# A change to a kernel

A Trainium2 kernel in raw Bass. Each change is traced through the code before it is run; then its result is given, and at the end why.

## The inputs

From the reference program:

~~~python
kernel_name = 'mk_metaformer_d1_conv_nchw128_b10ce7'
~~~

The reference program's inputs, by name, type and shape:

~~~text
x: float32 [2, 128, 64, 64]
L0_conv_b1_offw: float32 [2, 128, 1, 1]
L0_conv_b1_offb: float32 [2]
L0_conv_b1_modw: float32 [1, 128, 1, 1]
L0_conv_b1_modb: float32 [1]
L0_conv_b1_regw: float32 [256, 128, 1, 1]
L0_conv_b1_gng: float32 [256]
L0_conv_b1_gnb: float32 [256]
L0_conv_b2_offw: float32 [2, 128, 1, 1]
L0_conv_b2_offb: float32 [2]
L0_conv_b2_modw: float32 [1, 128, 1, 1]
L0_conv_b2_modb: float32 [1]
L0_conv_b2_regw: float32 [256, 128, 1, 1]
L0_conv_b2_gng: float32 [256]
L0_conv_b2_gnb: float32 [256]
L0_conv_b3_offw: float32 [18, 128, 3, 3]
L0_conv_b3_offb: float32 [18]
L0_conv_b3_modw: float32 [9, 128, 3, 3]
L0_conv_b3_modb: float32 [9]
L0_conv_b3_regw: float32 [256, 128, 3, 3]
L0_conv_b3_gng: float32 [256]
L0_conv_b3_gnb: float32 [256]
L0_conv_b4_offw: float32 [98, 128, 7, 7]
L0_conv_b4_offb: float32 [98]
L0_conv_b4_modw: float32 [49, 128, 7, 7]
L0_conv_b4_modb: float32 [49]
L0_conv_b4_regw: float32 [256, 128, 7, 7]
L0_conv_b4_gng: float32 [256]
L0_conv_b4_gnb: float32 [256]
L0_conv_pool_w: float32 [256, 128, 1, 1]
L0_conv_pool_gng: float32 [256]
L0_conv_pool_gnb: float32 [256]
L0_conv_fuse_w: float32 [128, 1280, 1, 1]
L0_conv_fuse_gng: float32 [128]
L0_conv_fuse_gnb: float32 [128]
L0_ffn_sigma: float32 [16]
L0_ffn_phi: float32 [4096, 16]
L0_ffn_M_u: float32 [4, 3, 128, 128]
L0_ffn_M_phi_plus: float32 [4, 16, 128, 128]
L0_ffn_M_phi_minus: float32 [4, 16, 128, 128]
L0_ffn_log_weights: float32 [4]
L0_ffn_gumbel: float32 [4]
~~~

## The kernel

This version passes the check below. Parts that the changes do not touch are left out, as marked.

~~~python
import concourse.bass as bass
from concourse import mybir
from contextlib import ExitStack
B, C, H, W = 2, 128, 64, 64
# ... lines 5 to 11 stand in the diff
TS = H + 3
TROWS = TS * TS
CH = 512
GI = HW // CH
XR = 2 * HP + 28
HR = CH // W + 2 * PAD
NG = B * GI
RING = 6
KF = 16
HALF = HW // 2
SEG = 4
S = 16
NB = HALF // S
NF = NB
KC = 4
FG = 8
SLOTS = 2 * FG
NI = B * NF // FG
ROWS = 6 * S
EX = 2 * S + 1
NFC = 2 * (NBR + 1)
F32 = mybir.dt.float32
F32R = mybir.dt.float32r
I32 = mybir.dt.int32
ALU = mybir.AluOpType
ACT = mybir.ActivationFunctionType
AX = mybir.AxisListType
class Steps:
    def __init__(self, eng, sem, base=0):
        self.eng, self.sem, self.base, self.n = eng, sem, base, 0
    def then(self, ins):
        self.n += 1
        ins.then_inc(self.sem, 1)
        self.eng.wait_ge(self.sem, self.base + self.n)
def flat(ap):
    n = len(ap.shape) - 1
    names = " ".join("abcdef"[:n])
    return ap.rearrange(f"p {names} -> p ({names})")
def stage_normalise(nc, x, table, ident, eps6, xsum, xn_dram, w_om, wom):
    ctx = ExitStack()
    with ctx:
        sb = lambda name, shape, dt=F32: ctx.enter_context(nc.sbuf_tensor(name, shape, dt))
        sem = lambda name: ctx.enter_context(nc.semaphore(name))
        LNB = 4
        xg = [sb(f"xg{h}", [C, CH]) for h in range(LNB)]
# ... lines 57 to 63 left out
        ps_x = [ctx.enter_context(nc.psum_tensor(f"ps_x{h}", [128, 4, C], F32)) for h in range(LNB)]
        ps_n = [ctx.enter_context(nc.psum_tensor(f"ps_n{h}", [128, CH], F32)) for h in range(LNB)]
# ... lines 66 to 87 left out
        def _(pool):
            for h in range(LNB):
                pool.dma_start(xg[h][:, :], x[0, :, h * CH:h * CH + CH]).then_inc(x_loaded[h], 16)
            pool.memset(zero[:], 0.0).then_inc(zero_set, 1)
            pool.memset(xnpad[:], 0.0).then_inc(pad_zeroed, 1)
            with pool.Fori(1, NK) as k:
                for h in range(LNB):
                    pool.wait_ge(x_turned, k * LNB + h + 1)
                    pool.sem_inc(gate, 1)
                    pool.dma_start(xg[h][:, :], x[bass.ds(k // IK, 1), :, bass.ds((k % IK) * (LNB * CH) + h * CH, CH)]
                                   .rearrange("b c n -> (b c) n")).then_inc(x_loaded[h], 16)
        @block.sync
        def _(sp):
# ... lines 101 to 112 left out
            with sp.Fori(0, B) as b:
                with sp.Fori(0, IK) as i:
                    for h in range(LNB):
                        sp.wait_ge(xn_ready, (b * IK + i) * LNB + h + 1 + LNB)
                        for half in range(2):
                            src = xn[h][64 * half:64 * half + 64, :, :]
                            for slot, (dy, dx) in enumerate(((0, 0), (0, 1), (1, 0), (1, 1))):
                                y0 = b * TS + i * (8 * LNB) + (h * 8 + half + 2 - dy)
                                dst = tab2[bass.ds(y0, 4, step=2), 2 - dx:2 - dx + W, slot * C:(slot + 1) * C]
# ... lines 122 to 170 left out
        def _(act):
            act.sem_inc(xn_copied, LNB)
            act.wait_ge(pad_zeroed, 1)
            act.sem_inc(gate, 1)
            with act.Fori(0, B) as b:
                with act.Fori(0, IK) as i:
                    k = b * IK + i
                    for h in range(LNB):
                        act.wait_ge(var_ready, k * LNB + h + 1)
                        nc.scalar.activation(sd[h][:, :], mv[h][:, :, 1], ACT.Sqrt, bias=eps6[:, 0:1])\
                            .then_inc(sd_ready, 1)
                    for h in range(LNB):
                        act.wait_ge(xn_turned, k * LNB + h + 1 + LNB)
                        act.sem_inc(gate, 1)
                        nc.scalar.activation(
                            xnpad[:, bass.ds(b * HP + i * (8 * LNB) + h * 8 + PAD, 8), PAD:PAD + W],
                            ps_n[h][:, :].rearrange("p (y x) -> p y x", x=W), ACT.Copy).then_inc(xn_copied, 1)
            act.wait_ge(xn_copied, NG + LNB)
            act.dma_start(xn_dram, xnpad[:]).then_inc(xn_stored, 16)
            act.wait_ge(xn_stored, 16)
def stage_branches(nc, xn_dram, table, wom, base_om, bias_om, row_off, img_off, regw, ident, y_dram, ystats):
    ctx = ExitStack()
    with ctx:
        sb = lambda name, shape, dt=F32: ctx.enter_context(nc.sbuf_tensor(name, shape, dt))
        sem = lambda name: ctx.enter_context(nc.semaphore(name))
        pair = lambda name: [sem(f"{name}{h}") for h in range(2)]
        base = sb("base", [128, 3, TAPS])
        rowt = sb("rowt", [128, (NG + 1) * 4])
        imgt = sb("imgt", [128, (NG + 1) * 4])
        win = sb("win", [C, 7, HR, W])
        P = sb("P", [128, 3, TAPS])
        sg = sb("sg", [128, TAPS])
        pi = sb("pi", [128, 2, TAPS], I32)
        fl = sb("fl", [128, 2, TAPS])
        gt = sb("gt", [128, 2, TAPS])
        fr = sb("fr", [128, 2, TAPS])
        a = sb("a", [128, 2, TAPS])
        rowf = a[:, 0, :]
        idx_next = sb("idx_next", [128, TAPS, 4], I32)
        wts_next = sb("wts_next", [128, TAPS, 4, 2, 2])
        R = sb("R", [C, TAPS, O])
        idx = sb("idx", [128, TAPS, 4], I32)
        wts = sb("wts", [128, TAPS * 16])
        G = [sb(f"G{s}", [128, 4, 4 * C]) for s in range(RING)]
# ... lines 215 to 222 stand in the diff
        base_ready = sem("base_ready")
        win_loaded = sem("win_loaded")
        om_done = sem("om_done")
        om_read = sem("om_read")
        mod_ready = sem("mod_ready")
        sig_ready = sem("sig_ready")
        sig_used = sem("sig_used")
        step = sem("om_step")
        offsets_ready = sem("offsets_ready")
        handed = pair("handed")
        r_loaded = sem("r_loaded")
        gathered = [sem(f"gathered{s}") for s in range(RING)]
        first_corner = sem("first_corner")
        corner = sem("corner")
        blended = sem("blended")
        turned = sem("turned")
        copied = sem("copied")
        summed = sem("summed")
        evacuated = sem("evacuated")
        measured = sem("measured")
        stored = [sem(f"y_stored{h}") for h in range(3)]
        gate = sem("c_gate")
        SPLIT = TAPS // 2
        parts = ((0, SPLIT), (SPLIT, TAPS))
        TILE_STEPS = 11
        WINDOW_STEP = 4 * TILE_STEPS + 4
        block = ctx.enter_context(nc.Block())
        ends = [t0 + n for t0, n in BRANCHES]
        centre = 24
# ... lines 252 to 260 stand in the diff
            sp.dma_start(P[:], bias_om.rearrange("(a k) t -> a k t", a=1).to_broadcast([128, 3, TAPS]))\
                .then_inc(params, 16)
            sp.dma_start(rowt[:], row_off).then_inc(params, 16)
            sp.dma_start(imgt[:], img_off).then_inc(params, 16)
            for h in range(3):
                sp.sem_inc(stored[h], 16)
            def load_window(n, kx):
                row = n * (CH // W) + (n >> 3) * (2 * PAD)
                rows = xn_dram[:, 0:HR, kx:kx + W] if isinstance(n, int) and n == 0 else \
                    xn_dram[:, bass.ds(row, HR), kx:kx + W]
                sp.dma_start(win[:, kx, :, :], rows).then_inc(win_loaded, 16)
            def hand(u):
                lo, hi = parts[u]
                sp.dma_start(idx[:, lo:hi, :], idx_next[:, lo:hi, :]).then_inc(handed[u], 16)
                sp.dma_start(wts[:, 16 * lo:16 * hi], flat(wts_next[:])[:, 16 * lo:16 * hi]).then_inc(handed[u], 16)
            def store(g, br):
                sp.wait_ge(evacuated, g * NBR + (br + 3))
                sp.dma_start(y_dram[bass.ds(g, 1), br, :, :, :].rearrange("g h p n -> (g p) h n"),
                             yb[YB[br]][:, :, :]).then_inc(stored[YB[br]], 16)
            for kx in range(7):
                load_window(0, kx)
            sp.dma_start(R[:], regw).then_inc(r_loaded, 16)
            sp.wait_ge(offsets_ready, 1)
            for u in range(2):
                hand(u)
            for kx in range(7):
                load_window(1, kx)
            with sp.Fori(0, NG) as g:
                sp.wait_ge(offsets_ready, g + 2)
                for u in range(2):
                    sp.wait_ge(blended, g * TAPS + parts[u][1] + RING)
                    hand(u)
                    for kx in range(6) if u == 0 else (6,):
                        if u == 0:
# ... lines 295 to 303 stand in the diff
                sp.wait_ge(handed[h], 32 * (NG + 1))
            sp.wait_ge(win_loaded, 7 * 16 * (NG + 2))
        @block.gpsimd
        def _(pool):
            with pool.Fori(0, NG) as g:
                for k in range(TAPS):
                    if k in (0, SPLIT):
                        pool.wait_ge(handed[k // SPLIT], g * 32 + 32)
                        pool.sem_inc(gate, 1)
                    pool.wait_ge(blended, g * TAPS + k + 1)
                    pool.sem_inc(gate, 1)
                    for j in range(4):
                        pool.indirect_dma_start(G[k % RING][:, j, :], None, table,
                                                bass.IndirectOffsetOnAxis(ap=idx[:, k, j:j + 1], axis=0))\
                            .then_inc(gathered[k % RING], 16)
        def groups(eng, body, rows, weights, after):
            for j in range(4):
                rows(0, j)
                weights(0, j)
            eng.sem_inc(gate, 1)
            with eng.Fori(0, NG) as g:
                eng.wait_ge(handed[0], g * 32 + 32)
                eng.sem_inc(gate, 1)
                for lo, hi, tr, tw in ((0, 2, 0, None), (2, 3, None, 0), (3, 4, 1, None), (4, 5, None, 1), (5, 6, 2, None),
                                       (6, 7, None, 2), (7, 8, 3, 3), (8, 9, None, None)):
                    if lo == 5:
# ... lines 330 to 345 stand in the diff
            def rows(n, j):
                m = n * 4 + j
                act.wait_ge(mod_ready, m + 1)
                act.wait_ge(sig_used, m + 1)
                nc.scalar.activation(sg[:, :], P[:, 2, :], ACT.Sigmoid).then_inc(sig_ready, 1)
            def weights(n, j):
                pass
# ... lines 353 to 362 stand in the diff
                n = g * TAPS + q * RING + i
# ... lines 364 to 384 stand in the diff
            dve.sem_inc(blended, RING)
            dve.sem_inc(measured, 2)
            dve.sem_inc(sig_used, 1)
            dve.wait_ge(params, 64)
            nc.vector.tensor_tensor(base[:], base[:], P[:], ALU.add).then_inc(base_ready, 1)
            dve.wait_ge(base_ready, 1)
            ROW_STEPS, WEIGHT_STEPS = 10, 4
            PER = ROW_STEPS + WEIGHT_STEPS
            def rows(n, j):
                m = n * 4 + j
                st = Steps(dve, step, m * PER)
                dve.wait_ge(om_done, m + 1)
                st.then(nc.vector.tensor_tensor(P[:], ps_o[j % 2][:, :, 0:TAPS], base[:], ALU.add))
                dve.sem_inc(om_read, 1)
                dve.sem_inc(mod_ready, 1)
                col = lambda t: t[:, m:m + 1] if isinstance(m, int) else t[:, bass.ds(m, 1)]
                st.then(nc.vector.tensor_scalar(P[:, 0, :], P[:, 0, :], col(rowt), 0.0, ALU.add, ALU.max))
                st.then(nc.vector.tensor_scalar(P[:, 0:2, :], P[:, 0:2, :], 0.0, float(H + 2), ALU.max, ALU.min))
                st.then(nc.vector.tensor_copy(pi[:], P[:, 0:2, :]))
                st.then(nc.vector.tensor_copy(fl[:], pi[:]))
                st.then(nc.vector.tensor_tensor(gt[:], fl[:], P[:, 0:2, :], ALU.is_gt))
                st.then(nc.vector.tensor_tensor(fl[:], fl[:], gt[:], ALU.subtract))
                st.then(nc.vector.tensor_tensor(fr[:], P[:, 0:2, :], fl[:], ALU.subtract))
                st.then(nc.vector.scalar_tensor_tensor(rowf, fl[:, 0, :], float(TS), fl[:, 1, :], ALU.mult, ALU.add))
                if j == 0 and not isinstance(n, int):
                    for u in range(2):
                        dve.wait_ge(handed[u], n * 32)
                st.then(nc.vector.tensor_scalar(idx_next[:, :, j], rowf, col(imgt), None, ALU.add))
                assert st.n == ROW_STEPS
            def weights(n, j):
                m = n * 4 + j
                st = Steps(dve, step, m * PER + ROW_STEPS)
                dve.wait_ge(sig_ready, m + 1)
                st.then(nc.vector.scalar_tensor_tensor(a[:, 1, :], sg[:], 2.0, fr[:, 0, :], ALU.mult, ALU.mult))
                st.then(nc.vector.scalar_tensor_tensor(a[:, 0, :], sg[:], 2.0, a[:, 1, :], ALU.mult, ALU.subtract))
                dve.sem_inc(sig_used, 1)
                for r in range(2):
                    last = nc.vector.tensor_tensor(wts_next[:, :, j, r, 1], a[:, r, :], fr[:, 1, :], ALU.mult)
                st.then(last)
                for r in range(2):
                    last = nc.vector.tensor_tensor(wts_next[:, :, j, r, 0], a[:, r, :], wts_next[:, :, j, r, 1],
                                                   ALU.subtract)
                st.then(last)
# ... lines 428 to 446 stand in the diff
                    dve.sem_inc(gate, 1)
                    for half in range(2):
                        last = nc.vector.bn_stats(ystats[:, 2 * br + half, bass.ds(g * 6, 6)],
                                                  yb[YB[br]][:, half, :])
                    last.then_inc(measured, 1)
            groups(dve, body, rows, weights, after)
            dve.wait_ge(measured, NBR * NG + 2)
        @block.tensor
        def _(pe):
            pe.sem_inc(turned, 3)
            pe.sem_inc(summed, 2)
            pe.sem_inc(om_read, 2)
            def convolve(n, j, lo, hi):
                m = n * 4 + j
                if lo == 0:
                    if j == 0:
                        pe.wait_ge(win_loaded, n * 112 + 112)
                    pe.wait_ge(om_read, m + 1)
                for t in conv_taps[lo:hi]:
                    ky, kx = divmod(t, 7)
                    last = nc.tensor.matmul(ps_o[j % 2][:, :, 0:columns(t)],
                                            win[:, kx, 2 * j + ky:2 * j + ky + 2, :].rearrange("c y x -> c (y x)"),
                                            wom[:, t, :, 0:columns(t)], start=(t == centre), stop=(t == conv_taps[-1]),
                                            skip_group_check=True)
                if hi == 49:
                    last.then_inc(om_done, 1)
            for j in range(4):
                convolve(0, j, 0, 49)
            pe.wait_ge(r_loaded, 16)
            with pe.Fori(0, NG) as g:
                def turn(k):
                    pe.wait_ge(blended, g * TAPS + k + 1 + RING)
                    for j in range(4):
                        last = nc.tensor.transpose(ps_t[k % 2][:, 128 * j:128 * j + 128], acc[k % 3][:, j, :], ident[:, :])
                    last.then_inc(turned, 1)
                def contract(k):
                    br = [k < e for e in ends].index(True)
# ... lines 484 to 497 stand in the diff
                        share = lambda i: 49 * i // (TILE_STEPS - 1)
                        convolve(g + 1, j, share(i - 1), share(i))
                contract(TAPS - 1)
def group_affine(dve, act_sem, st, sq, var, sd, a, b, gm, gamma, beta, ready, nc):
    st.then(nc.vector.tensor_tensor(sq, gm[:, 0, :], gm[:, 0, :], ALU.mult))
    st.then(nc.vector.tensor_tensor(var, gm[:, 1, :], sq, ALU.subtract))
    st.then(nc.vector.tensor_scalar(var, var, 0.0, None, ALU.max))
    dve.sem_inc(ready, 1)
    dve.wait_ge(act_sem, 1)
    st.then(nc.vector.reciprocal(sd, sd))
    st.then(nc.vector.tensor_tensor(a, gamma, sd, ALU.mult))
    st.then(nc.vector.tensor_tensor(b, gm[:, 0, :], a, ALU.mult))
    st.then(nc.vector.tensor_tensor(b, beta, b, ALU.subtract))
def stage_fuse(nc, y_dram, ystats, xsum, pool_w, fuse_w, gnp, gnf, blk16, blk8, eps5, fu, fa, fb):
    ctx = ExitStack()
    with ctx:
        sb = lambda name, shape, dt=F32: ctx.enter_context(nc.sbuf_tensor(name, shape, dt))
        sem = lambda name: ctx.enter_context(nc.semaphore(name))
        pw = sb("pw", [C, O])
        fw = sb("fw", [128, NFC, C])
        gp = sb("gp", [128, 2, B, NFC])
        gf = sb("gf", [C, 2, B])
        mv = sb("mv", [128, B, 2 * NBR, 2])
        me = sb("me", [128, 2, B * NFC])
        gm = sb("gm", [128, 2, B * NFC])
        sq = sb("sq", [128, B * NFC])
        var = sb("var", [128, B * NFC])
        sd = sb("sd", [128, B * NFC])
        ya = sb("ya", [128, B * NFC])
        ybb = sb("ybb", [128, B * NFC])
        xmean = sb("xmean", [C, B])
        y5 = sb("y5", [128, B, 2])
        z5 = sb("z5", [128, 2, B])
        bias5 = sb("bias5", [C, B])
        YR = 4
        yin = [sb(f"yin{h}", [128, 2 * NBR, CH]) for h in range(YR)]
        fstats = sb("fstats", [C, NG * 6])
        fmv = sb("fmv", [C, B, 2])
        fme = sb("fme", [C, 2, B])
        fgm = sb("fgm", [C, 2, B])
        fsq = sb("fsq", [C, B])
        fvar = sb("fvar", [C, B])
        fsd = sb("fsd", [C, B])
        ps_s = ctx.enter_context(nc.psum_tensor("ps_s", [128, 2, 64], F32))
        ps_f = [ctx.enter_context(nc.psum_tensor(f"ps_f{h}", [C, CH], F32)) for h in range(YR)]
# ... lines 543 to 567 left out
        def _(sp):
            sp.dma_start(pw[:], pool_w).then_inc(params, 16)
            sp.dma_start(fw[:], fuse_w).then_inc(params, 16)
            sp.dma_start(gp[:], gnp).then_inc(params, 16)
            sp.dma_start(gf[:], gnf).then_inc(params, 16)
            with sp.Fori(0, NG // YR) as i:
                for h in range(YR):
                    sp.wait_ge(fused, i * YR + h + 1)
                    sp.dma_start(yin[h][:], y_dram[bass.ds(i * YR + h, 1), :, :, :, :]
                                 .rearrange("g b h p n -> (g p) (b h) n")).then_inc(y_loaded[h], 16)
        @block.tensor
        def _(pe):
# ... lines 580 to 582 left out
            for half in range(2):
                last = nc.tensor.matmul(ps_s[:, half, 0:B], pw[:, 128 * half:128 * half + 128], xmean[:, :],
# ... lines 585 to 590 left out
            for half in range(2):
                last = nc.tensor.matmul(ps_s[:, 1, 0:B], fw[:, 2 * NBR + half, :], z5[:, half, :],
                                        start=(half == 0), stop=(half == 1))
            last.then_inc(b5_summed, 1)
            with pe.Fori(0, NG // YR) as i:
                for h in range(YR):
                    pe.wait_ge(z_ready, i * YR + h + 1)
                    pe.wait_ge(fu_ready, i * YR + h + 1)
                    for n in range(2 * NBR):
                        last = nc.tensor.matmul(ps_f[h][:, :], fw[:, n, :], yin[h][:, n, :],
                                                start=(n == 0), stop=(n == 2 * NBR - 1))
# ... lines 602 to 605 left out
        def _(act):
# ... lines 607 to 612 left out
            with act.Fori(0, B) as b:
                with act.Fori(0, GI // YR) as i:
                    k = b * (GI // YR) + i
                    def copy_out(h):
                        act.wait_ge(fused, k * YR + h + 1 + YR)
                        act.sem_inc(gate, 1)
                        nc.scalar.activation(fu[:, bass.ds(b * HW + i * (YR * CH) + h * CH, CH)], ps_f[h][:, :],
                                             ACT.Identity, bias=bias5[:, bass.ds(b, 1)]).then_inc(fu_ready, 1)
                    for h in range(YR):
                        act.wait_ge(y_loaded[h], k * 16 + 16)
                        act.sem_inc(gate, 1)
                        for n in range(2 * NBR):
                            last = nc.scalar.activation(yin[h][:, n, :], yin[h][:, n, :], ACT.Relu,
                                                        bias=ybb[:, bass.ds(b * NFC + n, 1)],
                                                        scale=ya[:, bass.ds(b * NFC + n, 1)])
# ... lines 628 to 634 left out
        def _(dve):
            st = Steps(dve, step)
            nc.vector.tensor_scalar(xmean[:], xsum[:], 1.0 / HW, None, ALU.mult).then_inc(xm_ready, 1)
            for b in range(B):
                for n in range(2 * NBR):
                    last = nc.vector.bn_aggr(mv[:, b, n, :], ystats[:, n, b * GI * 6:(b + 1) * GI * 6])
            st.then(last)
            m0, m1 = view(me[:, 0, :])[:, :, 0:2 * NBR], view(me[:, 1, :])[:, :, 0:2 * NBR]
# ... lines 643 to 647 left out
            nc.vector.tensor_copy(view(me[:, 0, :])[:, :, 2 * NBR:], y5[:])
            nc.vector.tensor_tensor(view(me[:, 1, :])[:, :, 2 * NBR:], y5[:], y5[:], ALU.mult).then_inc(me_ready, 1)
# ... lines 650 to 656 left out
            st.then(nc.vector.tensor_tensor(z5v, y5[:], view(ya[:])[:, :, 2 * NBR:], ALU.mult))
            st.then(nc.vector.tensor_tensor(z5v, z5v, view(ybb[:])[:, :, 2 * NBR:], ALU.add))
# ... lines 659 to 661 left out
            with dve.Fori(0, NG // YR) as i:
                for h in range(YR):
                    dve.wait_ge(fu_ready, i * YR + h + 1 + YR)
                    dve.sem_inc(gate, 1)
                    nc.vector.bn_stats(fstats[:, bass.ds(i * (6 * YR) + h * 6, 6)],
                                       fu[:, bass.ds(i * (YR * CH) + h * CH, CH)]).then_inc(fu_measured, 1)
# ... lines 668 to 678 left out
def stage_sum(nc, x, fu, fa, fb, accum):
    ctx = ExitStack()
    with ctx:
        sb = lambda name, shape, dt=F32: ctx.enter_context(nc.sbuf_tensor(name, shape, dt))
        sem = lambda name: ctx.enter_context(nc.semaphore(name))
        xg = [sb(f"t_xg{h}", [C, CH]) for h in range(2)]
        rb = [sb(f"t_rb{h}", [C, CH]) for h in range(2)]
# ... lines 686 to 692 left out
        NC = CH // (2 * S)
        @block.sync
        def _(sp):
            with sp.Fori(0, B) as b:
                with sp.Fori(0, NH) as i:
                    for h in range(2):
                        sp.wait_ge(t_added[h], b * NH + i + 1)
                        sp.dma_start(xg[h][:, :], x[bass.ds(b, 1), :, bass.ds(i * (2 * CH) + h * CH, CH)]
                                     .rearrange("b c n -> (b c) n")).then_inc(x_loaded[h], 16)
        @block.scalar
        def _(act):
            with act.Fori(0, B) as b:
                with act.Fori(0, NH) as i:
                    for h in range(2):
                        act.wait_ge(t_added[h], b * NH + i + 1)
                        act.sem_inc(gate, 1)
                        nc.scalar.activation(rb[h][:, :], fu[:, bass.ds(b * HW + i * (2 * CH) + h * CH, CH)], ACT.Relu,
                                             bias=fb[:, bass.ds(b, 1)], scale=fa[:, bass.ds(b, 1)])\
                            .then_inc(relu_ready[h], 1)
        @block.vector
        def _(dve):
            for h in range(2):
                dve.sem_inc(t_added[h], 1)
            with dve.Fori(0, B) as b:
                with dve.Fori(0, NH) as i:
                    for h in range(2):
# ... lines 719 to 722 left out
                        nc.vector.tensor_tensor(
                            accum[:, bass.ds(b * 2, 2), :, bass.ds(i * (2 * NC) + h * NC, NC)],
                            by_block(rb[h]), by_block(xg[h]), ALU.add).then_inc(t_added[h], 1)
def stage_tokens(nc, ident, eps5, accum, uT, dft, dft_edge, spec_dram):
    ctx = ExitStack()
    with ctx:
# ... lines 729 to 737 left out
        hi = [sb(f"spec_hi{h}", [128, 2, CH], F32R) for h in range(2)]
        lo = [sb(f"spec_lo{h}", [128, 2, CH], F32R) for h in range(2)]
        ehi = sb("edge_hi", [128, B, 2, C], F32R)
        elo = sb("edge_lo", [128, B, 2, C], F32R)
        ps_x = [ctx.enter_context(nc.psum_tensor(f"ps_tx{h}", [NB, 4, C], F32)) for h in range(2)]
        ps_n = ctx.enter_context(nc.psum_tensor("ps_tn", [C, 4, NB], F32))
        ps_d = [ctx.enter_context(nc.psum_tensor(f"ps_td{h}", [128, 2, CH], F32)) for h in range(2)]
        ps_e = ctx.enter_context(nc.psum_tensor("ps_te", [128, 2, C], F32))
# ... lines 746 to 766 left out
        PARTS = ((0, hi, ehi), (1, hi, ehi), (2, lo, elo))
        def bins(b, half, h, s, n):
            return spec_dram[b * NF + 64 * half:b * NF + 64 * half + 64, h, :, s:s + n, :]\
                .rearrange("f r s d -> f r (s d)")
        @block.sync
        def _(sp):
            sp.dma_start(fwd[:], dft.rearrange("n (h m) -> n h m", h=2)).then_inc(params, 16)
            sp.dma_start(fwd_edge[:], dft_edge.rearrange("n (h m) -> n h m", h=2)).then_inc(params, 16)
            for n, (b, p, q) in enumerate(chunks):
                sp.wait_ge(lo_ready, n + 1)
                for half in range(2):
                    for h, t, _ in PARTS:
                        sp.dma_start(bins(b, half, h, (S + 1) * p + 4 * q, 4),
                                     t[n % 2][:, half, :].bitcast(F32)).then_inc(spec_stored[n % 2], 16)
                if p == 1 and q == QS - 1:
                    sp.wait_ge(elo_ready, b + 1)
                    for half in range(2):
                        for h, _, t in PARTS:
                            sp.dma_start(bins(b, half, h, S, 1), t[:, b, half, :].bitcast(F32))\
# ... lines 786 to 793 left out
        def _(act):
# ... lines 795 to 797 left out
            def copy_out(n):
                b, p, q = chunks[n]
                act.wait_ge(u_turned, n + 1)
                last = nc.scalar.activation(uT[:, 2 * b + p, 1 + 4 * q:5 + 4 * q, :], ps_n[:, :, :], ACT.Copy)
                if q == QS - 1:
                    last = nc.scalar.activation(uT[:, 2 * b + p, 0, 1:NB], ps_n[:, 3, 0:NB - 1], ACT.Copy)
# ... lines 804 to 807 left out
                for half in range(2):
                    last = nc.scalar.activation(hi[n % 2][:, half, :], ps_d[n % 2][:, half, :], ACT.Copy)
                last.then_inc(hi_ready, 1)
                if p == 1 and q == QS - 1:
                    act.wait_ge(edge_done, b + 1)
                    nc.scalar.activation(ehi[:, b, :, :], ps_e[:, :, :], ACT.Copy).then_inc(ehi_ready, 1)
# ... lines 814 to 821 left out
        def _(pe):
# ... lines 823 to 830 left out
            def transform(n):
# ... lines 832 to 840 left out
                for half in range(2):
                    last = nc.tensor.matmul(ps_d[n % 2][:, half, :], fwd[:, half, :], flat(un[n % 2][:]),
                                            start=True, stop=True)
                last.then_inc(transformed, 1)
                if p == 1 and q == QS - 1:
                    if b:
                        pe.wait_ge(elo_ready, b)
                    for half in range(2):
                        last = nc.tensor.matmul(ps_e[:, half, :], fwd_edge[:, half, :], un[n % 2][:, 3, :],
# ... lines 850 to 857 left out
        def _(dve):
# ... lines 859 to 879 left out
            def split(n):
# ... lines 881 to 883 left out
                for half in range(2):
                    last = nc.vector.tensor_tensor(lo[h][:, half, :], ps_d[h][:, half, :],
                                                   hi[h][:, half, :].bitcast(F32), ALU.subtract)
# ... lines 887 to 897 left out
def stage_mixtures(nc, phi, dft_taps, m_phi, m_u, sigma, logw, gumbel, accum, uT, mh, ml, hot, kern_dram, t_dram):
    ctx = ExitStack()
    with ctx:
# ... lines 901 to 917 left out
        ps_m = [ctx.enter_context(nc.psum_tensor(f"ps_m{q}", [C, 4, NB], F32)) for q in range(2)]
        ps_k = [ctx.enter_context(nc.psum_tensor(f"ps_k{q}", [NF, CH], F32)) for q in range(2)]
# ... lines 920 to 945 left out
        def _(sp):
            sp.dma_start(taps_dft[:], dft_taps.rearrange("n (q f) -> n q f", q=4)).then_inc(phi_loaded, 16)
            sp.dma_start(windows[:], bass.AP(tensor=phi.tensor, offset=0,
# ... lines 949 to 970 left out
        def _(act):
# ... lines 972 to 977 left out
            for n, (q, c) in enumerate(kernels):
                act.wait_ge(k_done, n + 1)
                nc.scalar.activation(khi[:, q, c, :], ps_k[n % 2][:, :], ACT.Copy).then_inc(k_high, 1)
            act.wait_ge(sig_rooted, 2)
            for k in range(KF):
                c, n = divmod(k, KC)
                act.wait_ge(mt_ready, c + 1)
                nc.scalar.activation(mh[:, :, k, :], mt[c % 2][:, :, n, :], ACT.Copy, scale=sg[:, k:k + 1])\
                    .then_inc(m_rounded, 1)
        @block.vector
        def _(dve):
# ... lines 989 to 1019 left out
            def add_regions(hi):
                nonlocal n
                while n < hi:
                    b, p, q = regions[n]
                    dve.wait_ge(mixed, n + 1)
                    acc = accum[:, 2 * b + p, 4 * q:4 * q + 4, :]
                    nc.vector.tensor_tensor(acc, acc, ps_m[n % 2][:, :, :], ALU.add).then_inc(added, 1)
# ... lines 1027 to 1047 left out
        def _(pe):
# ... lines 1049 to 1055 left out
            for n, (b, p, q) in enumerate(regions):
                pe.wait_ge(added, n + 1)
                for lo, hi, seg in SEGMENTS:
                    for lag in range(3):
                        src, shift = (p - lag) % 2, (p - lag) // 2
                        s0 = 1 + 4 * q + shift
                        last = nc.tensor.matmul(ps_m[n % 2][:, :, lo:hi], mus[:, lag, seg, :],
                                                uT[:, 2 * b + src, s0:s0 + 4, lo:hi],
                                                start=(lo == 0 and lag == 0), stop=(lag == 2), skip_group_check=True)
                last.then_inc(mixed, 1)
def stage_spectral(nc, spec_dram, kern_dram, y2_dram, mh, ml, ident):
    ctx = ExitStack()
    with ctx:
# ... lines 1069 to 1074 left out
        yo = sb("yo", [C, CH])
        yt = sb("yt", [128, 4, C])
        BANKS = 4
        ps_v = [ctx.enter_context(nc.psum_tensor(f"ps_v{q}", [C, CH], F32)) for q in range(BANKS)]
        ps_y = [ctx.enter_context(nc.psum_tensor(f"ps_yf{q}", [C, CH], F32)) for q in range(2)]
        ps_r = ctx.enter_context(nc.psum_tensor("ps_yr", [128, 4, C], F32))
# ... lines 1081 to 1095 left out
        def _(sp):
            with sp.Fori(0, B) as b:
                with sp.Fori(0, NF // FG) as g:
                    i = b * (NF // FG) + g
                    for c in range(2):
                        for j in range(FG):
                            sp.wait_ge(convolved, i * (2 * SLOTS) + (SLOTS * c + 2 * j + 2))
                            if c == 0:
                                for lo, s0, n in ((0, 0, 1), (1, S, 2)):
                                    src = bass.AP(tensor=spec_dram.tensor, offset=s0 * C,
                                                  ap=[[3 * 2 * EX * C, B * NF], [C, S], [EX * C, 6], [1, n * C]])
                                    sp.dma_start(ut[j][:, lo:lo + n, :].rearrange("p a d -> p (a d)").bitcast(F32),
                                                 src[bass.ds(i * FG + j, 1), :, :, :]
                                                 .rearrange("f s h d -> (f s) h d")).then_inc(loaded[j], 16)
                            for r in range(2):
                                src = bass.AP(tensor=kern_dram.tensor, offset=r * QROW + c * (QROW // 2),
                                              ap=[[3 * 4 * QROW, NF], [KF, S], [2 * QROW, 6], [1, S * KF]])
                                sp.dma_start(tt[j][:, r, :].bitcast(F32), src[bass.ds(g * FG + j, 1), :, :, :]
# ... lines 1114 to 1117 left out
        def _(act):
            def high(i, c, n):
# ... lines 1120 to 1123 left out
                nc.scalar.activation(vh[c][:, n, :, :], spread(ps_v[n % BANKS]), ACT.Copy).then_inc(v_high, 1)
            def copy_y(i, q):
                act.wait_ge(mixed, i * 2 + 4)
                act.sem_inc(gate, 1)
                nc.scalar.activation(yo[:, :], ps_y[q][:, :], ACT.Copy).then_inc(y_copied, 1)
            def copy_yt(i):
# ... lines 1130 to 1132 left out
                nc.scalar.activation(yt[:, :, :], ps_r[:, :, :], ACT.Copy).then_inc(yt_copied, 1)
                act.wait_ge(yt_copied, i + 2)
                dst = y2_tiles[i:i + 1, :, :, :] if isinstance(i, int) else y2_tiles[bass.ds(i, 1), :, :, :]
# ... lines 1136 to 1173 left out
        def _(pe):
# ... lines 1175 to 1189 left out
            def mix(i, c, q, follow, turning):
# ... lines 1191 to 1194 left out
                for k in range(KF):
# ... lines 1196 to 1201 left out
                    for n, (m, v) in enumerate(((mh, vh), (mh, vl), (ml, vh))):
                        last = nc.tensor.matmul(ps_y[q][:, :], m[:, c, k, :], v[c][:, :, k, :],
# ... lines 1204 to 1217 left out
def stage_output(nc, y2_dram, t_dram, idft, hot, out):
    ctx = ExitStack()
    with ctx:
# ... lines 1221 to 1224 left out
        PARTS = 4
        PS = 2 * S // PARTS
        yd = [sb(f"yd{c}", [128, 2, PS, C]) for c in range(PARTS)]
        acc = [sb(f"o_acc{c}", [C, PS, NB]) for c in range(PARTS)]
        ob = [sb(f"ob{b}", [C, HW]) for b in range(B)]
        ps_i = [ctx.enter_context(nc.psum_tensor(f"ps_i{q}", [C, PS, NB], F32)) for q in range(4)]
# ... lines 1231 to 1242 left out
        def _(sp):
# ... lines 1244 to 1252 left out
            for b in range(B):
                sp.wait_ge(added, PARTS * (b + 1))
                for half in range(2):
                    sp.dma_start(out[b, :, HW // 2 * half:HW // 2 * (half + 1)],
                                 ob[b][:, HW // 2 * half:HW // 2 * (half + 1)]).then_inc(o_stored, 16)
            sp.wait_ge(o_stored, 16 * 2 * B)
        @block.scalar
        def _(act):
            for n, (b, c) in enumerate(parts):
# ... lines 1262 to 1264 left out
                act.dma_start(acc[c][:, :, :].rearrange("e s n -> e (s n)"),
                              t_dram[:, 2 * b + p, (S - PS - s0) * NB:(S - s0) * NB]).then_inc(acc_loaded[c], 16)
        @block.vector
        def _(dve):
# ... lines 1269 to 1279 left out
            for n, (b, c) in enumerate(parts):
# ... lines 1281 to 1284 left out
                nc.vector.tensor_tensor(tokens[:, S - PS - s0:S - s0, :, p], acc[c][:, :, :], ps_i[n % 4][:, :, :], ALU.add)\
# ... lines 1286 to 1298 left out
def program(nc, d):
    ctx = ExitStack()
    with ctx:
# ... lines 1302 to 1308 left out
        y_dram = nc.dram_tensor("y_dram", (NG, NBR, 2, 128, CH), F32, kind="Internal").ap()
# ... lines 1310 to 1315 left out
        ystats = sb("ystats", [128, 2 * NBR, NG * 6])
        fa = sb("fa", [C, B])
        fb = sb("fb", [C, B])
        const_loaded = ctx.enter_context(nc.semaphore("const_loaded"))
        with nc.Block() as block:
            @block.sync
            def _(sp):
                for t, name in ((ident, "ident"), (blk16, "blk16"), (blk8, "blk8")):
                    sp.dma_start(t[:], d[name]).then_inc(const_loaded, 16)
                sp.wait_ge(const_loaded, 48)
            @block.gpsimd
            def _(pool):
                pool.memset(eps6[:], 1e-6)
                pool.memset(eps5[:], 1e-5)
        with nc.sbuf_tensor("wom", [C, 49, 3, TAPS], F32) as wom:
            stage_normalise(nc, d["x"], table, ident, eps6, xsum, xn_dram, d["w_om"], wom)
            stage_branches(nc, xn_dram, table, wom, d["base_om"], d["bias_om"], d["row_off"], d["img_off"], d["regw"],
                           ident, y_dram, ystats)
        hot = sb("hot", [128, SEG])
        mh = sb("mh", [C, 2, KF, C], F32R)
        ml = sb("ml", [C, 2, KF, C], F32R)
        with nc.sbuf_tensor("accum", [C, 2 * B, S, NB], F32) as accum:
            with nc.sbuf_tensor("uT", [C, 2 * B, S + 1, NB], F32) as uT:
                with nc.sbuf_tensor("fu", [C, B * HW], F32) as fu:
                    stage_fuse(nc, y_dram, ystats, xsum, d["pool_w"], d["fuse_w"], d["gnp"], d["gnf"], blk16, blk8, eps5,
                               fu, fa, fb)
                    stage_sum(nc, d["x"], fu, fa, fb, accum)
                stage_tokens(nc, ident, eps5, accum, uT, d["dft"], d["dft_edge"], spec_dram)
                stage_mixtures(nc, d["phi"], d["dft_taps"], d["m_phi"], d["m_u"], d["sigma"], d["logw"], d["gumbel"],
                               accum, uT, mh, ml, hot, kern_dram, t_dram)
        stage_spectral(nc, spec_dram, kern_dram, y2_dram, mh, ml, ident)
        stage_output(nc, y2_dram, t_dram, d["idft"], hot, d["out"])
def kernel(**inputs):
    import numpy as np
    import concourse.bacc as bacc
    from concourse.bass_utils import run_bass_kernel_spmd as run
    g = {n: np.asarray(v) for n, v in inputs.items()}
    P = "L0_conv_"
    f = np.float32
    a = {}
    a["x"] = g["x"].reshape(B, C, HW)
    w_om = np.zeros((C, 7, 7, 3, TAPS), f)
    bias_om = np.zeros((3, TAPS), f)
    base = np.zeros((128, 3, TAPS), f)
# ... lines 1360 to 1366 stand in the diff
        w_om[:, lo:lo + k, lo:lo + k, 2, t0:t0 + n] = g[P + name + "_modw"].transpose(1, 2, 3, 0)
        bias_om[0:2, t0:t0 + n] = g[P + name + "_offb"].reshape(n, 2).T
        bias_om[2, t0:t0 + n] = g[P + name + "_modb"]
        ky, kx = np.divmod(np.arange(n), k)
        base[:, 0, t0:t0 + n] = (p[:, None] // W) + ky - k // 2 + 2
        base[:, 1, t0:t0 + n] = (p[:, None] % W) + kx - k // 2 + 2
        regw[:, t0:t0 + n, :] = g[P + name + "_regw"].reshape(O, C, n).transpose(1, 2, 0)
        t0 += n
    a["w_om"] = w_om.reshape(C, 49, 3, TAPS)
    a["bias_om"], a["base_om"], a["regw"] = bias_om, base, regw
# ... lines 1377 to 1387 stand in the diff
    grp = lambda n: (p[:, None] // n == p[None, :] // n).astype(f) / f(n)
    a["blk16"], a["blk8"] = grp(O // 16), grp(C // 16)
    Q = "L0_ffn_"
    phi = np.zeros((2, HALF + S, KF), f)
    phi[:, :HALF] = g[Q + "phi"].reshape(HALF, 2, KF)[::-1].transpose(1, 0, 2)
    a["phi"] = phi
    a["m_phi"] = np.stack([g[Q + "M_phi_plus"], g[Q + "M_phi_minus"]]).transpose(2, 3, 0, 1, 4)
    a["m_u"] = g[Q + "M_u"].transpose(2, 0, 1, 3)
    w = 2 * np.pi / (2 * NB)
    blk, frq = np.arange(NB)[:, None], np.arange(NF)[None, :]
    def transform(n):
        re, im = np.cos(w * n * frq), -np.sin(w * n * frq)
        im[:, 0] = np.where(n[:, 0] % 2, -1.0, 1.0)
        return re, im
    re, im = transform(blk)
    a["dft"] = np.stack([re, im], 2).reshape(NB, 2 * NF).astype(f)
    a["dft_edge"] = np.stack(transform(blk + 1), 2).reshape(NB, 2 * NF).astype(f)
    quarters = np.stack([re, im, -im, re], 1)
    quarters[:, 1, 0] = quarters[:, 2, 0] = 0.0
    quarters[:, 3, 0] = im[:, 0]
    a["dft_taps"] = quarters[::-1].reshape(NB, 4 * NF).astype(f)
    idft = np.stack([2 * np.cos(w * blk * frq), -2 * np.sin(w * blk * frq)], 2)
    idft[:, 0, 0], idft[:, 0, 1] = 1.0, im[:, 0]
    a["idft"] = (idft / (2 * NB)).reshape(NB, 2, 128).transpose(2, 1, 0).astype(f)
    a["sigma"], a["logw"], a["gumbel"] = g[Q + "sigma"], g[Q + "log_weights"], g[Q + "gumbel"]
    a = {n: np.ascontiguousarray(v) for n, v in a.items()}
    nc = bacc.Bacc("TRN2", target_bir_lowering=False, num_devices=1)
    d = {n: nc.dram_tensor(f"in_{n}", v.shape, mybir.dt.from_np(v.dtype), kind="ExternalInput").ap() for n, v in a.items()}
    d["out"] = nc.dram_tensor("out", (B, C, HW), F32, kind="ExternalOutput").ap()
    program(nc, d)
    r = run(nc, [{f"in_{n}": v for n, v in a.items()}], core_ids=[0])
    return r.results[0]["out"].reshape(B, C, H, W)
~~~

## The check

Each version is built for the chip and then run in the instruction-level simulator with its race detector on. The run must end, and the outputs must be finite and agree with the reference within bounds. A version can fail by a data race, a semaphore race, a deadlock, NaN or inf, wrong values, a read of memory that it has not written, or a refusal by the build. The simulator fills memory that was never written with NaN and refuses most reads of bytes that still belong to an earlier tile.

## Change 1, to the kernel above

~~~diff
--- before.py
+++ after.py
@@ -5,7 +5,7 @@
 HW = H * W
 O = 256
 TAPS = 49 + 9 + 1 + 1
-BRANCHES = ((0, 49), (49, 9), (58, 1), (59, 1))
+BRANCHES = ((0, 49), (49, 1), (50, 1), (51, 9))
 NBR = len(BRANCHES)
 PAD = 3
 HP = H + 2 * PAD
@@ -215,8 +215,9 @@
         acc = [sb(f"acc{h}", [128, 4, C]) for h in range(3)]
         sT = [sb(f"sT{h}", [C, CH]) for h in range(2)]
         yb = [sb(f"yb{h}", [128, 2, CH]) for h in range(3)]
-        YB = (0, 1, 0, 2)
-        ps_y = [ctx.enter_context(nc.psum_tensor(f"ps_y{h}", [128, 2, CH], F32)) for h in range(2)]
+        YB = (0, 1, 2, 1)
+        ps_y = ctx.enter_context(nc.psum_tensor("ps_y", [128, 2, CH], F32))
+        ps_a = [ctx.enter_context(nc.psum_tensor(f"ps_a{h}", [128, 4, C], F32)) for h in range(2)]
         ps_t = [ctx.enter_context(nc.psum_tensor(f"ps_t{h}", [C, CH], F32)) for h in range(2)]
         ps_o = [ctx.enter_context(nc.psum_tensor(f"ps_o{h}", [128, 3, 128], F32)) for h in range(2)]
         params = sem("om_params")
@@ -252,9 +253,7 @@
         conv_taps = sorted(range(49), key=lambda t: (t != centre, t))
         def columns(t):
             ky, kx = divmod(t, 7)
-            if t == centre:
-                return TAPS
-            return 58 if 2 <= ky <= 4 and 2 <= kx <= 4 else 49
+            return TAPS if 2 <= ky <= 4 and 2 <= kx <= 4 else 49
         @block.sync
         def _(sp):
             sp.dma_start(base[:], base_om).then_inc(params, 16)
@@ -295,9 +294,9 @@
                             sp.wait_ge(blended, g * TAPS + (WINDOW_STEP + 2 * kx + RING))
                         load_window(g + 2, kx)
                         if kx == 3:
-                            store(g, 0)
-                for br in range(1, NBR):
-                    store(g, br)
+                            for br in range(NBR - 1):
+                                store(g, br)
+                store(g, NBR - 1)
             for h in range(3):
                 sp.wait_ge(stored[h], 16 + 16 * YB.count(h) * NG)
             for h in range(2):
@@ -330,16 +329,16 @@
                         eng.wait_ge(handed[1], g * 32 + 32)
                         eng.sem_inc(gate, 1)
                     with eng.Fori(lo, hi) as q:
-                        body(g, q)
+                        body(g, q, lo == 8)
                     if tr is not None:
                         rows(g + 1, tr)
                     if tw is not None:
                         weights(g + 1, tw)
                     eng.sem_inc(gate, 1)
-                after(g, (0,))
+                after(g, (0, 1, 2))
                 with eng.Fori(9, 10) as q:
-                    body(g, q)
-                after(g, (1, 2, 3))
+                    body(g, q, False)
+                after(g, (3,))
         @block.scalar
         def _(act):
             act.sem_inc(evacuated, 2)
@@ -353,10 +352,10 @@
             def corner0(g, q, i):
                 n = g * TAPS + q * RING + i
                 act.wait_ge(gathered[i], (g * (TAPS // RING) + q) * 64 + 64)
-                act.wait_ge(turned, n + 1)
+                act.wait_ge(blended, n + (RING - 1))
                 act.sem_inc(gate, 1)
                 for j in range(4):
-                    last = nc.scalar.activation(acc[i % 3][:, j, :], G[i][:, j, 0:C], ACT.Copy,
+                    last = nc.scalar.activation(ps_a[i % 2][:, j, :], G[i][:, j, 0:C], ACT.Copy,
                                                 scale=wts[:, bass.ds(q * (16 * RING) + (i * 16 + j * 4), 1)])
                 last.then_inc(first_corner, 1)
             def copy_out(g, q, i):
@@ -364,21 +363,25 @@
                 act.wait_ge(turned, n + 4)
                 act.wait_ge(summed, n + 1)
                 nc.scalar.activation(sT[i % 2][:, :], ps_t[i % 2][:, :], ACT.Copy).then_inc(copied, 1)
-            def body(g, q):
+            def body(g, q, ending):
                 corner0(g, q, 0)
                 for i in range(1, RING):
                     corner0(g, q, i)
+                    if ending and 2 <= i <= 4:
+                        evacuate(g, i - 2)
                     copy_out(g, q, i - 1)
                 copy_out(g, q, RING - 1)
+            def evacuate(g, br):
+                act.wait_ge(summed, g * TAPS + ends[br] + 2)
+                n = YB.count(YB[br])
+                act.wait_ge(stored[YB[br]], g * (16 * n) + 16 * (YB[:br].count(YB[br]) + 1))
+                act.wait_ge(measured, g * NBR + (2 if br < NBR - 1 else br + 1))
+                for half in range(2):
+                    last = nc.scalar.activation(yb[YB[br]][:, half, :], ps_y[:, half, :], ACT.Copy)
+                last.then_inc(evacuated, 1)
             def after(g, brs):
-                for br in brs:
-                    act.wait_ge(summed, g * TAPS + ends[br] + 2)
-                    n = YB.count(YB[br])
-                    act.wait_ge(stored[YB[br]], g * (16 * n) + 16 * (YB[:br].count(YB[br]) + 1))
-                    act.wait_ge(measured, g * NBR + br + 1)
-                    for half in range(2):
-                        last = nc.scalar.activation(yb[YB[br]][:, half, :], ps_y[br % 2][:, half, :], ACT.Copy)
-                    last.then_inc(evacuated, 1)
+                if brs == (NBR - 1,):
+                    evacuate(g, NBR - 1)
             groups(act, body, rows, weights, after)
         @block.vector
         def _(dve):
@@ -428,19 +431,23 @@
                 assert st.n == WEIGHT_STEPS
                 if j == 3:
                     dve.sem_inc(offsets_ready, 1)
-            def body(g, q):
+            def body(g, q, ending):
                 for i in range(RING):
                     n = g * TAPS + q * RING + i
                     dve.wait_ge(first_corner, n + 1)
                     for c in range(1, 4):
-                        if c > 1:
-                            dve.wait_ge(corner, n * 2 + c - 1)
                         for j in range(4):
+                            if c > 1 and j % 2 == 0:
+                                dve.wait_ge(corner, n * 4 + (2 * c + j // 2 - 3))
+                            if c == 3 and j == 0:
+                                dve.wait_ge(turned, n + 1)
                             last = nc.vector.scalar_tensor_tensor(
-                                acc[i % 3][:, j, :], G[i][:, j, c * C:(c + 1) * C],
-                                wts[:, bass.ds(q * (16 * RING) + (i * 16 + j * 4 + c), 1)], acc[i % 3][:, j, :],
+                                (acc[i % 3] if c == 3 else ps_a[i % 2])[:, j, :], G[i][:, j, c * C:(c + 1) * C],
+                                wts[:, bass.ds(q * (16 * RING) + (i * 16 + j * 4 + c), 1)], ps_a[i % 2][:, j, :],
                                 ALU.mult, ALU.add)
-                        last.then_inc(corner if c < 3 else blended, 1)
+                            if c < 3 and j % 2 == 1:
+                                last.then_inc(corner, 1)
+                    last.then_inc(blended, 1)
             def after(g, brs):
                 for br in brs:
                     dve.wait_ge(evacuated, g * NBR + br + 3)
@@ -484,14 +491,16 @@
                     t0, n = BRANCHES[br]
                     pe.wait_ge(copied, g * TAPS + k + 1)
                     if k == t0:
-                        pe.wait_ge(evacuated, g * NBR + br + 1)
+                        pe.wait_ge(evacuated, g * NBR + br + 2)
                     for half in range(2):
-                        last = nc.tensor.matmul(ps_y[br % 2][:, half, :], R[:, k, 128 * half:128 * half + 128],
+                        last = nc.tensor.matmul(ps_y[:, half, :], R[:, k, 128 * half:128 * half + 128],
                                                 sT[k % 2][:, :], start=(k == t0), stop=(k == ends[br] - 1))
                     last.then_inc(summed, 1)
                 for k in range(TAPS):
+                    if k in ends:
+                        contract(k - 1)
                     turn(k)
-                    if k:
+                    if k and k not in ends:
                         contract(k - 1)
                     j, i = divmod(k, TILE_STEPS)
                     if j < 4 and i:
@@ -1360,7 +1369,7 @@
     regw = np.zeros((C, TAPS, O), f)
     p = np.arange(128)
     t0 = 0
-    for name, k in (("b4", 7), ("b3", 3), ("b1", 1), ("b2", 1)):
+    for name, k in (("b4", 7), ("b1", 1), ("b2", 1), ("b3", 3)):
         n, lo = k * k, (7 - k) // 2
         offw = g[P + name + "_offw"].reshape(n, 2, C, k, k)
         w_om[:, lo:lo + k, lo:lo + k, 0:2, t0:t0 + n] = offw.transpose(2, 3, 4, 1, 0)
@@ -1377,11 +1386,11 @@
     m = np.arange((NG + 1) * 4)
     a["row_off"] = np.broadcast_to((2 * (m % (4 * GI))).astype(f), (128, m.size))
     a["img_off"] = np.broadcast_to((np.minimum(m // (4 * GI), B - 1) * TROWS).astype(f), (128, m.size))
-    order = ("b4", "b3", "b1", "b2", "pool")
+    order = ("b4", "b1", "b2", "b3", "pool")
     gnp = np.stack([np.concatenate([g[P + n + s].reshape(2, 128) for n in order]) for s in ("_gng", "_gnb")])
     a["gnp"] = np.repeat(gnp.transpose(2, 0, 1)[:, :, None, :], B, axis=2)
     a["gnf"] = np.repeat(np.stack([g[P + "fuse_gng"], g[P + "fuse_gnb"]], 1)[:, :, None], B, axis=2)
-    fw = g[P + "fuse_w"].reshape(C, 5, 2, 128)[:, [3, 2, 0, 1, 4]]
+    fw = g[P + "fuse_w"].reshape(C, 5, 2, 128)[:, [3, 0, 1, 2, 4]]
     a["fuse_w"] = fw.reshape(C, NFC, 128).transpose(2, 1, 0)
     a["pool_w"] = g[P + "pool_w"].reshape(O, C).T
     a["ident"] = np.eye(128, dtype=f)
~~~

### Trace

1. The diff, hunk by hunk.
 - BRANCHES becomes 49, 1, 1, 9, so `ends` = 49, 50, 51, 60.
 - YB becomes (0,1,2,1). `ps_y` shrinks to one [128,2,512] tensor, and `ps_a[2]` of [128,4,128] is new.
 - `columns` returns TAPS for the inner 3x3 taps.
 - sp stores branches 0 to 2 at kx 3, and branch 3 at the end.
 - `groups` passes `ending`, and calls `after` with (0,1,2) and then (3,).
 - ACT's corner0 writes `ps_a`, and waits on `blended` instead of `turned`. ACT evacuates inside q = 8.
 - DVE accumulates in `ps_a`, and its last corner writes `acc`. `corner` now counts 4 per tap, and the `turned` wait sits here.
 - PE waits `evacuated` at br+2, and contracts before turning where k is in `ends`.
 - Host: branch order, GN order and the fuse_w permutation.

2. PSUM space and legality. `ps_y` takes 2 banks, `ps_a` 2, `ps_t` 2 and `ps_o` 2 (1536 bytes each, within one bank apiece). The total is 8, as before (4+2+2). ACT writes fp32 into `ps_a`. DVE's operands are G in SBUF, `ps_a` in PSUM and a [P,1] scalar in SBUF. That is one PSUM tensor input, within the limit that the Trainium skill's "PSUM — Partial Sum Buffer" page gives, and the writes are 4 bytes wide.

3. Can ACT overwrite `ps_a[i % 2]` while DVE still uses it? `act.wait_ge(blended, n + (RING - 1))` with an initial 6 means n-1 real blends, so taps 0..n-2 are finished. n=0 needs 5 and n=1 needs 6, both met at once. n=2 needs 7, so tap 0 is done. Parity holds across q and g, since 6 and 60 are even. While ACT writes tap n, DVE is at n-1 at most, in the other bank. No collision there.

4. The `corner` arithmetic. The c=1 increments give 4n+1 (after j=1) and 4n+2 (after j=3); c=2 gives 4n+3 and 4n+4. The waits 2c + j//2 - 3 come to: c=2, j=0: 4n+1; j=2: 4n+2; c=3, j=0: 4n+3; j=2: 4n+4. Each pair reads what the matching pair wrote. At n=959 the final value is 3840. The j=0 write rides on the increment of j=1. VectorE is a strict FIFO with each op held behind its predecessor's drain, and the old code's increment for four j worked on that footing. `blended` is attached to c=3, j=3, the last instruction.

5. `acc` reuse. ACT no longer writes it, so the old `turned` wait in corner0 went. DVE now waits `turned, n + 1` ahead of its first `acc` write. With the initial 3, turns 0..n-3 are done, and n-3 is the previous user of `acc[n % 3]`. All four j are written before `blended`, and turn(k) waits `k + 1 + RING`. Does anything else lean on the removed wait? sp loads windows after 48 blends. Blend 47 needs turned 48, hence turn(44), which follows convolve at k=43 in PE program order. The window protection survives. Pool's refill of G waits `blended`, which implies `first_corner`, so ACT's read is covered too.

6. Single `ps_y`. evacuated starts at 2. contract(0) of group g waits 4g+2, which is all of g-1's evacuations. contract(49) waits 4g+3, after evacuate 0; contract(50) waits 4g+4; contract(51) waits 4g+5. Each branch starts only after the previous read. In the other direction ACT waits summed at 60g+ends+2, which means contracts through ends-1 (initial 2). Start flags fall at 0, 49, 50 and 51, each clearing the bank of its own half.

7. Does the interleaving deadlock? ACT in q=8 runs c0(48), c0(49), out(48), c0(50), ev0, out(49), c0(51), ev1, out(50), c0(52), ev2, out(51), c0(53), out(52), out(53).
 - ev0 needs contract(48), which PE does before turn(49). It needs copied 49, given by out(48).
 - out(49) needs turn(49), hence blend 49, whose corner is already written.
 - ev1 needs contract(49), placed before turn(50), which needs ev0 and out(49). Both precede it.
 - ev2 needs contract(50), placed before turn(51), which needs out(50) and ev1. Both precede it.
 - out(51) needs turn(51), which is free by then. contract(51) follows turn(52), whose corner c0(52) is before ev2.
 With the ordinary order of turn before contract, ev0 would hang; `if k in ends: contract(k - 1)` prevents that. Contracts run once each: k=1..59 give 0..58, and the final call gives 59.

8. `ps_t` and `sT`. turn(k) follows contract(k-2), which waited copied k-1, so copy k-2 is over; the early contracts only strengthen this. copy_out waits summed n+1, so contract n-2 is done before `sT[i % 2]` is rewritten.

9. `yb`, `measured`, `stored`. For ev0, ev1 and ev2, `measured` 4g+2 means all four of g-1 (initial 2). ev3 needs 4g+4, so branches 0 and 1 of g are measured, including `yb[1]`. stored[1]: ev1 waits 32g+16, both stores of g-1; ev3 waits 32g+32, adding branch 1 of g. Only one store per buffer is in flight, so partial DMA counts cannot mix. The final count 16+32·NG fits two stores per group.

10. Cross-engine cycles through `after` and sp. DVE measures 0..2 after blend 53, waiting 4g+3..4g+5, and those evacuations need blends only through 50, g-1's measures and g-1's stores. c0(56) waits blend 54, behind the measures, which can finish. sp at kx=3 waits ev2, which needs store(g-1,3), issued already. ev3 needs store(g,1), issued at kx 3 after 54 blends; c=3 of tap 53 precedes DVE's measures, so that wait is met. Closed.

11. Offset convolution. Columns: 49..50 are the 1x1 branches, with weights only at the centre (lo=3). Ring taps now multiply zeros there, harmless because `w_om` is `np.zeros`. Columns 51..59 get all nine inner taps. The centre starts with all 60 columns, so every later column accumulates.

12. Host order. Old order b4,b3,b1,b2 with [3,2,0,1,4] implies b1=0, b2=1, b3=2, b4=3. New order b4,b1,b2,b3 needs [3,0,1,2,4], as written. The weight loop, GN and BRANCHES agree; y_dram and ystats are indexed by br.

13. Python details. `evacuate` is defined after `body` but before `groups` calls it. `ending` is true only for lo=8. ACT's `after` acts only for (3,).

14. Weighing. No fault was found. The riskiest new access is ACT's write of `ps_a[i % 2]`, closed by `act.wait_ge(blended, n + (RING - 1))`. The riskiest ordering is the in-loop evacuation, closed by the contract placed ahead of turn. The forecast is that the version passes.

Verdict before the run: it passes the check (chance of passing: 90 in 100).

### Result

The version passed the check. It also gave the right result on a Trainium2 chip.

## Why change 1 passed

A near version deadlocked:

~~~text
DeadlockException: Deadlock detected!
simulate(): machine quiescent with 11 timeline(s) still parked — deadlock:
  Core 0: ACT waits for DVE, DVE waits for ACT.
  The program has branches, so an instruction said to be still to come may never run.
  Core 0: ACT is stuck at I-2872 (Activation, kernel.py:380): measured (Sem148) is 2 and must be >= 3. DVE I-5456 (BNStats, kernel.py:456) would add 1, but comes 25 instructions after I-5413, where DVE is stuck; 3 more instructions would add to it.
[cut]
~~~

From that version to this one:

~~~diff
--- before.py
+++ after.py
@@ -376,5 +376,5 @@
                 n = YB.count(YB[br])
                 act.wait_ge(stored[YB[br]], g * (16 * n) + 16 * (YB[:br].count(YB[br]) + 1))
-                act.wait_ge(measured, g * NBR + br + 1)
+                act.wait_ge(measured, g * NBR + (2 if br < NBR - 1 else br + 1))
                 for half in range(2):
                     last = nc.scalar.activation(yb[YB[br]][:, half, :], ps_y[:, half, :], ACT.Copy)
~~~

The easiest place to break is the `measured` wait, because this change moves evacuations 0 to 2 inside ACT's q = 8 body. DVE counts a branch in `after(g, (0, 1, 2))`, reached only when all six taps 48 to 53 are blended.

`measured` starts at 2. The passing line asks g·4 + 2 for branches 0 to 2, which is all four measurements of group g-1. That is also enough for the data. `yb[0]` and `yb[2]` were last read by g-1's branches 0 and 2, and `yb[1]` by g-1's branch 3. Branch 3 asks 4g + 4, so group g's branch 1 has been read from `yb[1]` before it is overwritten.

The near version asked `g * NBR + br + 1`. At g = 0 this gives 1, 2 and 3, so branch 2 is the first that waits for a measurement of its own group. The message agrees: `measured` "is 2 and must be >= 3". Its BNStats is still ahead of DVE's stuck point. The message does not name DVE's wait. It is likely `dve.wait_ge(first_corner, n + 1)` for tap 53, since ACT issues corner 53 only after `evacuate(g, 2)`. The rule comes from the code: a wait inside the body may not need an increment that the other engine makes behind its body of the same group, when that body still needs something issued after the wait.

The trace in hindsight. The forecast was right. Step 9's count, "`measured` 4g+2 means all four of g-1 (initial 2)", with step 10's "g-1's measures", decided it. Two side claims are false.

Step 7, "With the ordinary order of turn before contract, ev0 would hang": turn(49) needs only blend 49, and c0(49) precedes ev0. contract(48) then needs copied 49, given by out(48), also before ev0. By the printed waits that order does not hang there (not run). Step 14's "closed by the contract placed ahead of turn" rests on the same error: the near version has that placement too and still deadlocked, so the `measured` count is what closes the ordering.

Step 4, "each op held behind its predecessor's drain": the Trainium skill's VectorE page says an instruction that is not held starts earlier, and that DRAIN does not make a same-engine read-after-write safe. The `corner` waits order the pairs.

The result settles the open order of evacuations, stores and measurements.

To carry over. When a buffer evacuation is moved into an engine's loop body, check that each count it waits for is reached by increments the other engine makes before it needs anything later in that body, and that the lowered count still covers the last reader of the overwritten buffer.
